# A change to a kernel

A Trainium2 kernel in raw Bass. Each change is traced through the code before it is run; then its result is given, and at the end why.

## The inputs

From the reference program:

~~~python
kernel_name = 'mk_decoder_postln_d2_seqx_r8_577a51'
~~~

The reference program's inputs, by name, type and shape:

~~~text
x: float32 [8, 256, 128]
ctx_1024: float32 [8, 512, 128]
L0_attn_ln_att_g: float32 [128]
L0_attn_ln_att_b: float32 [128]
L0_attn_ln_ffn_g: float32 [128]
L0_attn_ln_ffn_b: float32 [128]
L0_attn_att_time_decay: float32 [128]
L0_attn_att_time_first: float32 [128]
L0_attn_att_mix_k: float32 [128]
L0_attn_att_mix_v: float32 [128]
L0_attn_att_mix_r: float32 [128]
L0_attn_att_wk: float32 [128, 128]
L0_attn_att_wv: float32 [128, 128]
L0_attn_att_wr: float32 [128, 128]
L0_attn_att_wo: float32 [128, 128]
L0_attn_ffn_mix_k: float32 [128]
L0_attn_ffn_mix_r: float32 [128]
L0_attn_ffn_wk: float32 [128, 512]
L0_attn_ffn_wv: float32 [512, 128]
L0_attn_ffn_wr: float32 [128, 128]
L0_xattn_q_w: float32 [128, 128]
L0_xattn_k_w: float32 [128, 128]
L0_xattn_norm_w: float32 [128]
L0_xattn_gate_w: float32 [128, 128]
L0_xattn_gate_b: float32 [128]
L0_ffn_Wr: float32 [8, 128]
L0_ffn_W1: float32 [8, 128, 512]
L0_ffn_b1: float32 [8, 512]
L0_ffn_Wo: float32 [512, 128]
L0_ffn_bo: float32 [128]
L0_ffn_gamma: float32 [128]
L0_ffn_beta: float32 [128]
L1_attn_W_attn: float32 [128, 384]
L1_attn_b_attn: float32 [384]
L1_attn_W_proj: float32 [128, 128]
L1_attn_b_proj: float32 [128]
L1_xattn_Wq: float32 [1024, 128]
L1_xattn_bq: float32 [1024]
L1_xattn_Wk: float32 [1024, 128]
L1_xattn_bk: float32 [1024]
L1_xattn_Wv: float32 [1024, 128]
L1_xattn_bv: float32 [1024]
L1_xattn_Wo: float32 [128, 1024]
L1_ffn_Wr: float32 [128, 8]
L1_ffn_br: float32 [8]
L1_ffn_W1: float32 [8, 128, 512]
L1_ffn_b1: float32 [8, 512]
L1_ffn_W2: float32 [8, 512, 128]
L1_ffn_b2: float32 [8, 128]
~~~

## The kernel

This version passes the check below. Parts that the changes do not touch are left out, as marked.

~~~python
from contextlib import ExitStack
import concourse.bass as bass
from concourse import mybir
F32 = mybir.dt.float32
BF16 = mybir.dt.bfloat16
U32 = mybir.dt.uint32
ALU = mybir.AluOpType
ACT = mybir.ActivationFunctionType
AX = mybir.AxisListType
P = 128
D = 128
BATCH, SEQ, CTX = 8, 256, 512
GROUP = 2
# ... lines 14 to 60 left out
):
    with ExitStack() as stack:
# ... lines 63 to 99 left out
        before = sb("before", [P, P], BF16)
# ... lines 101 to 241 left out
        ps = stack.enter_context(nc.psum_tensor("ps", [P, 8, 512], F32))
# ... lines 243 to 266 left out
        mix_ready, kvr_ps, kvr_ready = semaphore("mix_ready"), semaphore("kvr_ps"), semaphore("kvr_ready")
# ... lines 268 to 291 left out
        far_keys_ready, far_ps, far_ready = (semaphore(n) for n in ("far_keys_ready", "far_ps", "far_ready"))
# ... lines 293 to 331 left out
                       (R_MR, mix_r), (R_FMK, ffn_mix_k), (R_FMR, ffn_mix_r), (R_NORMW, norm_w)):
            first_rows.append((col_rows[row:row + 1, :], one_row(v)))
        N_FIRST = len(first_rows)
        mix_loads = [(wk[:, :], att_wk), (wv[:, :], att_wv), (wr[:, :], att_wr)]
        rec_loads = [
            (col_rows[R_BATT:R_BATT + 2, :], a1_b[0:2 * D].rearrange("(j p) -> j p", p=P)),
            (col_rows[R_BQ:R_BQ + PAIRS, :], x1_bq.rearrange("(j p) -> j p", p=P)),
            (col_rows[R_BK:R_BK + PAIRS, :], x1_bk.rearrange("(j p) -> j p", p=P)),
            (col_rows[R_B1:R_B1 + E * HT, :], m1_b1.rearrange("e (h p) -> (e h) p", p=P)),
            (col_rows[R_B2:R_B2 + E, :], m1_b2),
            (col_rows[R_XBV:R_XBV + PAIRS, :], x1_bv.rearrange("(j p) -> j p", p=P)),
            (wo[:, :], att_wo), (fwk[:, :], ffn_wk), (fwv[:, :, :], half(ffn_wv, D)), (fwr[:, :], ffn_wr),
        ]
        for i, v in enumerate((gate_b, a1_b[2 * D:3 * D], m0_bo, a1_bp, m0_gamma, m0_beta, norm_w)):
            loads.append((rows[0:1, i * D:(i + 1) * D], one_row(v)))
        loads.append((rows[0:1, V_BR:V_BR + E], one_row(m1_br)))
        def col(i):
            return cols[:, i:i + 1]
        weight_turns = [([col_rows[0:N_FIRST, :]], cols[:, 0:N_FIRST]), ([col_rows[:, :]], cols[:, N_FIRST:N_COL])]
        for w in range(4):
            for g in range(0, PAIRS, 4):
                weight_turns.append(([xw_raw[:, w, g + i, :] for i in range(4)], xwT[:, w, g:g + 4, :]))
        weight_turns.append(([gw_raw[:, :]], gwT[:, :]))
        weight_turns.append(([wr0_raw[:, :]], wr0T[:, :]))
        N_TURNS = len(weight_turns)
        broadcast_rows = [(rows[0:1, lo:min(lo + 512, N_ROW)], row_bc[:, lo:min(lo + 512, N_ROW)])
                          for lo in range(0, N_ROW, 512)]
        own_w, past_w = ([kv_more[:, i, w * D:(w + 1) * D] for w in range(3)] for i in range(2))
        N_SETUP = N_TURNS + 2 + len(broadcast_rows)
        SETUP_BANKS = 4
        XT_BANKS = ((0, 0), (0, 7), (0, 2), (0, 2), (0, 2))
        x_v = x.rearrange("(i b) (t p) d -> i p (b t) d", b=GROUP, p=P)
        out_v = out.rearrange("(i b) (t p) d -> i p (b t) d", b=GROUP, p=P)
        ctx_v = ctx_in.rearrange("(i b) (t p) d -> i p (b t) d", b=GROUP, p=P)
        def at(view, it):
            if isinstance(it, int):
                return view[it, :, :, :]
            return view[bass.ds(it, 1), :, :, :].squeeze(0)
        block = stack.enter_context(nc.Block())
        @block.sync
        def _(sp):
            def load_x(it):
                sp.dma_start(X0[:, :, :], at(x_v, it)).then_inc(x_loaded, 16)
            def load_ctx(it):
                sp.dma_start(ctx[:, :, :], at(ctx_v, it)).then_inc(ctx_loaded, 16)
            def store(it):
                sp.wait_ge(out_ready, it * GROUP + GROUP)
                sp.dma_start(at(out_v, it), Y[:, :, :]).then_inc(out_stored, 16)
            load_x(0)
            for dst, src in mix_loads:
                sp.dma_start(dst, src).then_inc(mix_loaded, 16)
            for dst, src in rec_loads:
                sp.dma_start(dst, src).then_inc(rec_loaded, 16)
            for dst, src in loads:
                sp.dma_start(dst, src).then_inc(weights_loaded, 16)
            load_ctx(0)
            sp.dma_start(b1_rest, m0_b1).then_inc(b1_loaded, 16)
            for dst, src in layer_loads:
                sp.dma_start(dst, src).then_inc(layers_loaded, 16)
            sp.wait_ge(b1_split, 1)
            sp.dma_start(b1_parts[E:2 * E, :], b1_mid[:, :]).then_inc(b1_placed, 16)
            sp.dma_start(b1_parts[2 * E:3 * E, :], b1_low[:, :]).then_inc(b1_placed, 16)
            with sp.Fori(0, ITERS - 1) as it:
                sp.wait_ge(o_ps, it * (PAIRS * GROUP) + GROUP)
                load_x(it + 1)
                sp.wait_ge(o_ps, it * (PAIRS * GROUP) + 4 * GROUP)
                load_ctx(it + 1)
                store(it)
            store(ITERS - 1)
            sp.wait_ge(out_stored, 16 * ITERS + 1)
        @block.tensor
        def _(pe):
            def keep_awake(b, count):
                for _ in range(count):
                    pe.transpose(ps[:, b, 2 * P:3 * P], ident[:, :], ident[:, :])
            def turn_seq(src, b, seq):
                for t in range(seq * QT, (seq + 1) * QT):
                    last = pe.transpose(ps[:, b, t * P:(t + 1) * P], src[:, t, :], ident[:, :])
                return last
            def turn(src, b):
# ... lines 412 to 419 stand in the diff
                pe.wait_ge(xT_ready, (it * LAYERS + n - 1) * GROUP + seq + 1)
            def token_major(b, lhs, w):
                for t in range(TT):
                    last = pe.matmul(ps[:, b, t * D:(t + 1) * D], lhs[:, t * P:(t + 1) * P], w, start=True, stop=True)
                return last
            def token_major_seq(b, lhs, w, seq):
                for t in range(seq * QT, (seq + 1) * QT):
                    last = pe.matmul(ps[:, b, t * D:(t + 1) * D], lhs[:, t * P:(t + 1) * P], w, start=True, stop=True)
                return last
            def set_up(n):
                if n >= SETUP_BANKS:
                    pe.wait_ge(wT_sb, n - SETUP_BANKS + 1)
                b, i = n % SETUP_BANKS, n - N_TURNS
                if n < N_TURNS:
                    for g, src in enumerate(weight_turns[n][0]):
                        k = src.shape[0]
                        last = pe.transpose(ps[:, b, g * P:g * P + k], src, ident[0:k, 0:k])
                elif i == 0:
                    last = pe.matmul(ps[:, b, 0:D], qw[:, :], kw[:, :], start=True, stop=True)
                elif n == N_SETUP - 1:
                    pe.wait_ge(cols_ready, 4)
                    for j in range(PAIRS):
                        last = pe.matmul(ps[:, b, 0:D], xbv_wide[:, j, :], xwT[:, 3, j, :], start=(j == 0),
                                         stop=(j == PAIRS - 1))
                else:
                    row = broadcast_rows[i - 1][0]
# ... lines 446 to 451 stand in the diff
                pe.wait_ge(ctx_loaded, n * 16 + 16)
                for g in range(2):
                    for i in range(4):
                        last = pe.transpose(ps[:, b + g, i * P:(i + 1) * P], ctx[:, 4 * g + i, :], ident[:, :])
                    last.then_inc(ctxT_ps, 1)
            def rec_turn(n, k, b):
                for seq in range(GROUP):
                    pe.wait_ge(xhat_ready, n * (2 * GROUP) + (k - 1) * GROUP + seq + 1)
                    last = turn_seq(NHAT, b, seq)
                last.then_inc(hT_ps, 1)
            def rec_project(n, i, b):
                z, w = ((zk, wk), (zv, wv), (zr, wr))[i]
                if i == 0:
                    pe.wait_ge(mix_ready, n * 3 + 1)
                else:
                    pe.wait_ge(vr_mix_ready, n * 2 + i)
                pe.matmul(bank(b), w[:, :], z[:, :, :], start=True, stop=True).then_inc(kvr_ps, 1)
            def rec_attend(n):
                pe.wait_ge(wkv_ready, n + 1)
                token_major(4, rec[:, :, :].rearrange("p b s -> p (b s)"), wo[:, :]).then_inc(att_ps, 1)
            def rec_widen(n, h):
                if h == 0:
                    pe.wait_ge(mix_ready, n * 3 + 2)
                if h == 3:
                    pe.wait_ge(kf_relu, n * HT + 1)
                pe.matmul(bank((6, 7, 5, 6)[h]), fwk[:, h * P:(h + 1) * P], zk[:, :, :], start=True, stop=True)\
                    .then_inc(kf_ps, 1)
            def rec_gate(n):
                pe.wait_ge(mix_ready, n * 3 + 3)
                pe.wait_ge(kf_relu, n * HT + 2)
                token_major(7, zr[:, :, :].rearrange("p b s -> p (b s)"), fwr[:, :]).then_inc(rf_ps, 1)
            def rec_narrow(n, seq):
                pe.wait_ge(kf_ready, n * HT + HT)
                for t in range(seq * QT, (seq + 1) * QT):
                    for h in range(HT):
                        last = pe.matmul(ps[:, 5 + seq, t * D:(t + 1) * D], big2[:, h, t * P:(t + 1) * P],
                                         fwv[:, h, :], start=(h == 0), stop=(h == HT - 1))
                last.then_inc(ffn_ps, 1)
            def first_turn(k):
                pe.wait_ge(xhat_ready, 2 * k - 1)
                turn_seq(NHAT, 5, 0).then_inc(half_turned, 1)
                pe.wait_ge(xhat_ready, 2 * k)
                turn_seq(NHAT, 4, 1).then_inc(hT_ps, 1)
            def first_keys(seq):
                if seq == 0:
                    pe.wait_ge(half_ready, 1)
                    pe.wait_ge(mix_ready, 1)
                else:
                    pe.wait_ge(hT_ready, 1)
                o = ps[:, 6 + seq, seq * SEQ:(seq + 1) * SEQ]
                pe.matmul(o, own_w[0], hT[:, seq, 1:SEQ + 1], start=True, stop=False)
                return pe.matmul(o, past_w[0], hT[:, seq, 0:SEQ], start=False, stop=True)
            def first_project(w, b):
                pe.wait_ge(vr_mix_ready, w)
                pe.matmul(bank(b), own_w[w], hT[:, :, 1:SEQ + 1], start=True, stop=False)
                pe.matmul(bank(b), past_w[w], hT[:, :, 0:SEQ], start=False, stop=True).then_inc(kvr_ps, 1)
            def first_recurrent(n):
                first_turn(1)
                first_keys(0).then_inc(half_key_ps, 1)
                first_keys(1).then_inc(kvr_ps, 1)
                first_project(1, 5)
# ... lines 513 to 521 stand in the diff
                turn_ctx(n, 2)
                for seq in range(GROUP):
                    pe.wait_ge(ctxT_ready, n * 2 + seq + 1)
# ... lines 525 to 530 stand in the diff
                rec_narrow(n, 0)
                rec_narrow(n, 1)
                project_v(5, 3, 1)
                pe.wait_ge(consts_ready, 1)
            def memory(it):
                for seq in range(GROUP):
                    project_k(6, 1 + seq, seq)
                turn_x(it, 1)
                for seq in range(GROUP):
                    project_v(6, 4 + seq, seq)
# ... lines 541 to 546 stand in the diff
                last.then_inc(nT_ps, 1)
                pe.wait_ge(qp_ready, it + 1)
                def context_logits(t):
                    b, base = t // QT, 2 * (t % 2)
                    pe.matmul(bank(base), qpT[:, t * P:(t + 1) * P], ctxT[:, b * CTX:(b + 1) * CTX], start=True, stop=True)
                def own_logits(t):
                    b, tq, base = t // QT, t % QT, 2 * (t % 2)
                    nk = (tq + 1) * P
                    q = qpT[:, t * P:(t + 1) * P]
                    k0 = b * SEQ + nk - P
                    if tq:
                        pe.matmul(ps[:, base + 1, 0:nk - P], q, nT[:, b * SEQ:k0], start=True, stop=True)
                    pe.matmul(ps[:, base + 1, nk - P:nk], ident_bf[:, :], causal[:, :], start=True, stop=False)
                    pe.matmul(ps[:, base + 1, nk - P:nk], q, nT[:, k0:k0 + P], start=False, stop=True)\
                        .then_inc(lg_ps, 1)
                def turn_probs(t):
                    pe.wait_ge(lg_exp, it * TT + t + 1)
                    if t == 0:
                        values_read(it, 6, 1)
                    lo = 0 if t == TT - 1 else 4 * 512
                    for k in range(KT + t % QT + 1):
                        last = pe.transpose(psf[:, lo + k * P:lo + (k + 1) * P],
                                            prob[:, t % 2, k * P:(k + 1) * P], ident[:, :])
                    last.then_inc(pT_ps, 1)
                def values(t):
                    b, tq = t // QT, t % QT
                    if t == 0:
                        pe.wait_ge(ntok_ready, it + 1)
                    if t == QT:
                        pe.wait_ge(gate_sum, it + 1)
                    pe.wait_ge(pT_ready, it * TT + t + 1)
                    n = KT + tq + 1
                    for k in range(n):
                        v = ctx[:, b * KT + k, :] if k < KT else nTok[:, b * QT + k - KT, :]
                        last = pe.matmul(ps[:, 6 + b, t * D:(t + 1) * D], probT[:, t // (TT - 1), k * P:(k + 1) * P], v,
                                         start=(k == 0), stop=(k == n - 1))
                    return last
                context_logits(0)
                context_logits(1)
                pe.wait_ge(nT_ready, it + 1)
                own_logits(0)
                own_logits(1)
                turned_x_read(it, 1)
                token_major(7, XT, gwT[:, :]).then_inc(gate_ps, 1)
                for t in range(TT):
                    if t < TT - 1:
                        turn_probs(t)
                    if t + 2 < TT:
                        context_logits(t + 2)
                        own_logits(t + 2)
                    if t == TT - 2:
                        turn_probs(TT - 1)
                    last = values(t)
                    if t % QT == QT - 1:
                        last.then_inc(av_ps, 1)
                project_k(7, 2, 0)
                project_k(7, 3, 1)
                project_v(7, 4, 0)
                project_v(7, 5, 1)
                project_k(0, 1, 0)
            def mixture_top1(it):
                turn_x(it, 2)
                keys_read(it, 7, 0)
                project_k(0, 2, 1)
                turned_x_read(it, 2, 0)
                keys_read(it, 0, 0)
                for t in range(TT):
                    if t == QT:
                        turned_x_read(it, 2, 1)
                    last = pe.matmul(ps[:, 1, t * E:(t + 1) * E], XT[:, t * P:(t + 1) * P], wr0T[:, :],
                                     start=True, stop=True)
                last.then_inc(route_ps, 1)
                values_read(it, 7, 1)
                project_v(0, 5, 0)
                project_v(0, 6, 1)
                project_k(2, 7, 0)
                keys_read(it, 0, 1)
                pe.wait_ge(onehot_ready, it + 1)
                for t in range(TT):
                    last = pe.transpose(ps[0:PARTS * E, 2, t * P:(t + 1) * P], onehot[:, t, :], ident[:, :])
# ... lines 627 to 684 left out
            def sparse_attention(it):
                turn_x(it, 3)
# ... lines 687 to 699 left out
                last.then_inc(qkv_ps, 1)
                token_major(7, XT, wattn[:, 2 * D:3 * D]).then_inc(qkv_ps, 1)
                def far_scores_of():
                    pe.wait_ge(far_keys_ready, it + 1)
                    for b in range(GROUP):
                        t = b * QT + 1
                        last = pe.matmul(ps[:, 4, b * P:(b + 1) * P], qT[:, t * P:(t + 1) * P], far_keys[:, b, :],
                                         start=True, stop=True)
                    last.then_inc(far_ps, 1)
                def mask_scores(u):
                    if u >= 2:
                        pe.wait_ge(s_arg, it * UNITS + u - 1)
                    for s in (2 * (u % 2), 2 * (u % 2) + 1):
                        pe.matmul(bank(s), ident_bf[:, :], causal[:, :].unsqueeze(1).to_broadcast([P, QUAD, P]),
                                  start=True, stop=False)
                def scores(u):
                    n = u // 2
                    t = SP_ORDER[n]
                    if n == 0:
                        pe.wait_ge(km_first, it + 1)
                    else:
                        pe.wait_ge(km_ready, it * (TT - 1) + n)
                    for s in (2 * (u % 2), 2 * (u % 2) + 1):
                        r = slice(s * SW, (s + 1) * SW)
                        last = pe.matmul(bank(s), qT[r, t * P:(t + 1) * P],
                                         km[n % 2][r, :], start=False, stop=True)
                    last.then_inc(s_ps, 1)
                def turn_probs(u):
                    pe.wait_ge(s_exp, it * UNITS + u + 1)
                    if u:
                        pe.wait_ge(sT_ready, it * UNITS + u)
                    else:
                        pe.wait_ge(far_ready, it + 1)
                    for i in range(2 * QUAD):
                        for w in range(2):
                            r = slice(w * DK, (w + 1) * DK)
                            last = pe.transpose(ps[:, 4 + w, i * DK:(i + 1) * DK], SP_[u % 2][r, i, :], ident[r, r])
                    last.then_inc(sT_ps, 1)
                def turn_far(n):
                    b = SP_ORDER[n] // QT
                    pe.wait_ge(g_exp, it * GROUP + b + 1)
                    values_bank_read(n)
                    pe.transpose(ps[:, 6 + n % 2, 2 * P:3 * P], G[:, b, :], ident[:, :]).then_inc(gT_ps, 1)
                def values_bank_read(n):
                    if n >= 2:
                        pe.wait_ge(oT_ready, it * TT + n - 1)
                    else:
                        pe.wait_ge(v_ready, it + 1)
                def values(n, parts=(0, P)):
                    t = SP_ORDER[n]
                    b, far, o = t // QT, t % QT == 1, 6 + n % 2
                    pe.wait_ge(sT_ready, it * UNITS + 2 * n + 2)
                    if n == 0:
                        pe.wait_ge(vq_ready, it + 1)
                    values_bank_read(n)
                    if far:
                        pe.wait_ge(gT_ready, it * GROUP + b + 1)
                    for c in parts:
                        for i in range(QUAD):
                            for s in range(STRIPS):
                                r = slice(s * SW, (s + 1) * SW)
                                moving = by_half(sp_turned[2 * n + s // 2])[:, :, (s % 2) * QUAD + i, :]
                                last = pe.matmul(ps[r, o, c:c + P], quad_ones[:, i, :] if c else VQ[i][:, t, r], moving,
                                                 start=(i == 0), stop=(i == QUAD - 1 and not far))
                        if far:
                            last = pe.matmul(ps[:, o, c:c + P],
                                             head_ones[:, :, :].rearrange("p h c -> p (h c)") if c else Vg[:, b, :],
                                             GT[:, b, :], start=False, stop=True)
                    if P in parts:
                        last.then_inc(so_ps, 1)
                def project(seq):
                    pe.wait_ge(oT_ready, it * TT + (seq + 1) * QT)
                    if seq == 0:
                        pe.wait_ge(s_arg, it * UNITS + UNITS - 1)
                    token_major_seq(1 + seq, qT, wproj[:, :], seq).then_inc(proj_ps, 1)
                pe.wait_ge(qk_ready, it * 2 + 2)
                def masked_scores(u):
                    mask_scores(u)
                    scores(u)
                masked_scores(0)
# ... lines 780 to 785 stand in the diff
                masked_scores(4)
                values(0)
                turn_probs(2)
                masked_scores(5)
                turn_probs(3)
                turn_far(1)
                masked_scores(6)
                turn_probs(4)
                masked_scores(7)
                turn_probs(5)
                values(1)
                turn_probs(6)
                turn_far(2)
                values(2, (0,))
                turn_probs(7)
                values(2, (P,))
                project(0)
                values(3)
                pe.wait_ge(s_arg, it * UNITS + UNITS)
                project_v(2, 3, 1)
                project(1)
                project_k(2, 4, 1)
                project_k(3, 5, 1)
                project_v(2, 7, 0)
            def cross_attention(it, more_groups=True):
                turn_x(it, 4)
                def scores(j, t):
                    if t == 0:
                        pe.wait_ge(q_ready, it * PAIRS + j + 1)
                    for h in range(2):
                        r = slice(h * DK, (h + 1) * DK)
                        pe.matmul(bank(2 * (t % 2) + h), QTs[r, j % 2, t * P:(t + 1) * P], keys_of(j, t // QT)[r, :],
                                  start=True, stop=True).then_inc(c_ps, 1)
                def turn_probs(j, t):
                    for h in range(2):
                        pe.wait_ge(c_exp, it * (NS * PAIRS) + j * NS + 2 * t + h + 1)
                        if h == 0:
                            if t == 0 and j >= 2:
                                pe.wait_ge(wo_added, it * (PAIRS - 1) + j - 1)
                            if t or j:
                                pe.wait_ge(cT_even, it * (TT * PAIRS) + j * TT + t)
                                pe.wait_ge(cT_odd, it * (TT * PAIRS) + j * TT + t)
                            else:
                                keys_read(it, 3, 1)
                        for k in range(KT):
                            for u in range(2):
                                r = slice(u * DK, (u + 1) * DK)
                                o = (h * KT + k) * DK
                                last = pe.transpose(ps[:, 4 + u, o:o + DK], cprob[r, 2 * (t % 2) + h, k * P:(k + 1) * P],
                                                    ident[r, r])
                        last.then_inc(cT_ps, 1)
                def turned_read(j, n):
                    for copied in (cT_even, cT_odd):
                        pe.wait_ge(copied, it * (TT * PAIRS) + j * TT + n)
                def values(j, seq):
                    if seq:
                        pe.wait_ge(context_ready, it * (PAIRS * GROUP) + j * GROUP + 1)
                    elif j:
                        pe.wait_ge(context_ready, it * (PAIRS * GROUP) + j * GROUP)
                    turned_read(j, (seq + 1) * QT)
                    for k in range(KT):
                        for h in range(2):
                            r = slice(h * DK, (h + 1) * DK)
                            o = (h * KT + k) * DK
                            last = pe.matmul(ps[r, 6, seq * SEQ:(seq + 1) * SEQ], values_of(j, seq)[:, k, r],
                                             cprobT[:, :, o:o + DK], start=(k == 0), stop=(k == KT - 1))
                    last.then_inc(o_ps, 1)
                def project_out(j, seqs, b):
                    pe.wait_ge(context_ready, it * (PAIRS * GROUP) + j * GROUP + seqs[-1] + 1)
                    for t in range(seqs[0] * QT, (seqs[-1] + 1) * QT):
                        for h in range(2):
                            r = slice(h * DK, (h + 1) * DK)
                            last = pe.matmul(ps[:, b + h, t * D:(t + 1) * D], CTs[r, j % 2, t * P:(t + 1) * P],
                                             xwT[r, 3, j, :], start=True, stop=True)
                    last.then_inc(wo_ps, 1)
                def queries_read(j):
                    pe.wait_ge(q_ready, it * PAIRS + j + 1)
                def beside_turns(j, t):
                    if t == 2 and j == PAIRS - 1:
                        project_out(j - 1, range(GROUP), 0)
                    if t == 3 and j == PAIRS - 1:
                        project_out(j, [0], 2)
                def beside_scores(j, t):
                    if t == 1 and j == 0:
                        queries_read(0)
                        project_q(it, 1, 7)
                    if t == 2 and j == 2 and more_groups:
                        queries_read(3)
                        rec_turn(it + 1, 1, 7)
                    if t == 2 and j in (3, 4) and more_groups:
                        queries_read(j + 1)
                        rec_project(it + 1, j - 3, 7)
                    if t == 3 and 0 < j < PAIRS - 1:
                        turned_read(j, TT)
                        project_out(j - 1, range(GROUP), 4)
                    if t == 3 and j + 2 < PAIRS:
                        queries_read(j + 1)
                        if j == 2 and more_groups:
                            pe.wait_ge(hT_ready, (it + 1) * 2 + 1)
                        if j in (3, 4) and more_groups:
                            pe.wait_ge(kvr_ready, (it + 1) * 3 + j - 2)
                        project_q(it, j + 2, 7)
                    if t == 3 and j == 6 and more_groups:
                        queries_read(7)
                        rec_project(it + 1, 2, 7)
                values_read(it, 2, 0)
                for seq in range(GROUP):
                    turned_x_read(it, 4, seq)
                    r = slice(seq * SEQ, (seq + 1) * SEQ)
                    last = pe.matmul(ps[:, 7, r], xwT[:, 0, 0, :], XT[:, r], start=True, stop=True)
                last.then_inc(q_ps, 1)
                project_v(3, 6, 1)
                keys_read(it, 0, 1)
                scores(0, 0)
                values_read(it, 3, 1)
                scores(0, 1)
                for j in range(PAIRS):
                    for t in range(TT):
                        turn_probs(j, t)
                        beside_turns(j, t)
                        if t + 2 < TT:
                            scores(j, t + 2)
                        elif j + 1 < PAIRS:
                            scores(j + 1, t + 2 - TT)
                        beside_scores(j, t)
                        if t % QT == QT - 1:
                            values(j, t // QT)
# ... lines 913 to 919 stand in the diff
                    last = pe.matmul(ps[:, 1, t * E:(t + 1) * E], XT[:, t * P:(t + 1) * P], wr1[:, :],
                                     start=True, stop=True)
                last.then_inc(r1_ps, 1)
                if more:
                    turn_ctx(it + 1, 5)
                    for seq in range(GROUP):
                        pe.wait_ge(ctxT_ready, (it + 1) * 2 + seq + 1)
                        project_k(5, 3 + seq, seq)
                else:
                    keep_awake(6, 32)
                pe.wait_ge(two_hot, it + 1)
                for t in range(TT):
                    o = ps[:, 2, t * E:(t + 1) * E]
                    if t % QT:
                        pe.matmul(o, ones_bf[:, :], A_bf[:, t - 1, :], start=True, stop=False)
                    last = pe.matmul(o, before[:, :], A_bf[:, t, :], start=(t % QT == 0), stop=True)
                last.then_inc(pos_ps, 1)
                if more:
                    for seq in range(GROUP):
                        project_v(5, seq, seq)
                    keys_read(it + 1, 5, 1)
                else:
                    keep_awake(6, 18)
                pe.wait_ge(disp_ready, it + 1)
                for b in range(GROUP):
                    for tq in range(QT):
                        t = b * QT + tq
                        last = pe.matmul(ps[:, 3 + b, 0:SLOTS], X[:, t, :], disp[:, t, :], start=(tq == 0),
                                         stop=(tq == QT - 1))
                    last.then_inc(xb_ps, 1)
                def turn_comb():
                    pe.wait_ge(comb_ready, it + 1)
                    if more:
                        pe.wait_ge(kvr_ready, (it + 1) * 3 + 3)
                    for k in range(SB):
                        for t in range(TT):
                            n = min(P, SLOTS - k * P)
                            last = pe.transpose(ps[0:n, 5 + k, t * P:(t + 1) * P], comb[:, t, k * P:k * P + n],
                                                ident[:, :])
                    last.then_inc(combT_ps, 1)
                pe.wait_ge(xb_ready, it * GROUP + GROUP)
                W = GROUP * CAP
                def up(e):
                    for h in range(HT):
                        last = pe.matmul(ps[:, e % 2, h * W:(h + 1) * W], w1b[:, e, h * P:(h + 1) * P],
                                         xb[:, :, e * CAP:(e + 1) * CAP], start=True, stop=True)
                    last.then_inc(hid_ps, 1)
                def down(e):
                    pe.wait_ge(hid_ready, it * E + e + 1)
                    if e >= 2:
                        pe.wait_ge(y_ready, it * E + e - 1)
                    for h in range(HT):
                        last = pe.matmul(ps[:, 2 + e % 2, 0:W], w2b[:, e, h, :], hid[:, e % 2, h, :],
                                         start=(h == 0), stop=(h == HT - 1))
                    last.then_inc(y_ps, 1)
                if more:
                    values_read(it + 1, 5, 1)
                up(0)
                for e in range(E):
                    if e + 1 < E:
                        up(e + 1)
                    if more and e == 0:
                        rec_attend(it + 1)
                    down(e)
                    if e == 0:
                        turn_comb()
                    if more and e == 1:
                        pe.wait_ge(combT_ready, it + 1)
                        rec_turn(it + 1, 2, 5)
                    if more and 3 <= e < 3 + HT // 2:
                        rec_widen(it + 1, 2 * (e - 3))
                        rec_widen(it + 1, 2 * (e - 3) + 1)
                    if more and e == 5:
                        rec_gate(it + 1)
                    if more and e == 6:
                        rec_narrow(it + 1, 0)
                if more:
                    rec_narrow(it + 1, 1)
                pe.wait_ge(y_ready, it * E + E)
                for b in range(GROUP):
# ... lines 1000 to 1026 left out
        def _(act):
# ... lines 1028 to 1057 left out
            def rec_projected(n, i, b):
                act.wait_ge(kvr_ps, n * 3 + i + 1)
                copy((kS, vS)[i][:, :, :], seqs(b)).then_inc(kvr_ready, 1)
# ... lines 1061 to 1067 left out
            def rec_receptance(n, b):
                act.wait_ge(kvr_ps, n * 3 + 3)
                act.activation(rS[:, :, :], seqs(b), ACT.Sigmoid).then_inc(kvr_ready, 1)
# ... lines 1071 to 1083 left out
            def first_recurrent(n):
# ... lines 1085 to 1088 left out
                first_key(1).then_inc(kvr_ready, 1)
# ... lines 1090 to 1338 left out
        def _(pool):
# ... lines 1340 to 1428 left out
            def rec_numerator_gated(n):
                pool.drain()
                pool.wait_ge(kvr_ready, n * 3 + 3)
# ... lines 1432 to 1518 left out
        def _(dve):
# ... lines 1520 to 1572 left out
            def rec_running_max(n):
                dve.wait_ge(kvr_ready, n * 3 + 1)
# ... lines 1575 to 1654 left out
            def first_recurrent(n):
                dve.wait_ge(half_key_ready, 1)
                first_max(0)
                dve.wait_ge(kvr_ready, 1)
# ... lines 1659 to 1667 left out
                dve.wait_ge(kvr_ready, 2)
# ... lines 1669 to 2012 left out
~~~

## The check

Each version is built for the chip and then run in the instruction-level simulator with its race detector on. The run must end, and the outputs must be finite and agree with the reference within bounds. A version can fail by a data race, a semaphore race, a deadlock, NaN or inf, wrong values, a read of memory that it has not written, or a refusal by the build. The simulator fills memory that was never written with NaN and refuses most reads of bytes that still belong to an earlier tile. The race detector takes semaphore waits and drains, with what follows from them, as order. Queue order serves between TensorE's matmuls and transposes, except in the row-tile case below; on another engine it does not order a compute instruction's write after an earlier compute instruction's read, whatever the distance. It also counts as data races, when nothing orders them, two engines on one PSUM bank and 32-partition quadrant, reads included; two matmuls from different row tiles of one tiling mode into one bank and quadrant; and two Pool instructions in which different Q7 cores both read or both write the same 16 partitions, the cores being counted from each operand's start partition. A wait on an engine's compute instruction covers its earlier compute instructions. Most reads of SBUF or PSUM bytes last written under another tensor's name are refused, padding included.

## Change 1, to the kernel above

~~~diff
--- before.py
+++ after.py
@@ -412,8 +412,10 @@
                 for seq in range(GROUP):
                     last = turn_seq(src, b, seq)
                 return last
-            def turn_x(it, n):
-                for seq in range(GROUP):
+            def turn_x(it, n, between=0):
+                for seq in range(GROUP):
+                    if seq:
+                        keep_awake(6, between)
                     pe.wait_ge(layer_done, it * (LAYERS * GROUP) + (n - 1) * GROUP + seq + 1)
                     turn_seq(X, XT_BANKS[n - 1][seq], seq).then_inc(xT_ps, 1)
             def turned_x_read(it, n, seq=GROUP - 1):
@@ -446,6 +448,7 @@
                     last = pe.matmul(ps[:, b, 0:row.shape[1]], ones[0:1, :], row, start=True, stop=True)
                 last.then_inc(wT_ps, 1)
             pe.wait_ge(ident_ready, 1)
+            keep_awake(5, 20)
             pe.wait_ge(rows_loaded, 16 * len(first_rows))
             set_up(0)
             def turn_ctx(n, b):
@@ -513,9 +516,12 @@
                 first_project(2, 4)
                 pe.wait_ge(rec_loaded, 16 * len(rec_loads))
                 set_up(1)
+                pe.wait_ge(kvr_ready, 2)
+                keep_awake(5, 26)
                 pe.wait_ge(weights_loaded, 16 * len(loads))
                 for i in range(2, N_SETUP - 1):
                     set_up(i)
+                keep_awake(5, 14)
                 rec_attend(n)
                 set_up(N_SETUP - 1)
                 pe.wait_ge(wT_sb, N_SETUP)
@@ -525,6 +531,7 @@
                     project_k(5, seq, seq)
                 first_turn(2)
                 project_v(5, 2, 0)
+                keep_awake(3, 8)
                 for h in range(HT):
                     rec_widen(n, h)
                 rec_gate(n)
@@ -541,6 +548,7 @@
                 keys_read(it, 6, 1)
                 pe.wait_ge(xw_ready, it + 1)
                 pe.matmul(bank(3), qk_fold[:, :], OT[:, :], start=True, stop=True).then_inc(qp_ps, 1)
+                keep_awake(1, 8)
                 for seq in range(GROUP):
                     pe.wait_ge(nhat_ready, it * GROUP + seq + 1)
                     last = turn_seq(NHAT, 1, seq)
@@ -780,6 +788,7 @@
                 masked_scores(1)
                 far_scores_of()
                 masked_scores(2)
+                keep_awake(4, 7)
                 turn_probs(0)
                 masked_scores(3)
                 turn_probs(1)
@@ -913,7 +922,8 @@
                 project_out(PAIRS - 1, [1], 4)
                 keep_awake(6, 34)
             def mixture_top2(it, more=True):
-                turn_x(it, 5)
+                turn_x(it, 5, between=4)
+                keep_awake(6, 3)
                 for t in range(TT):
                     if t % QT == 0:
                         turned_x_read(it, 5, t // QT)
~~~

### Trace

1. Hunks in order.
(a) `turn_x` gains `between=0` and, when `seq` is 1, calls `keep_awake(6, between)`: bank 6, columns 256:384.
(b) `keep_awake(5, 20)` after `ident_ready`: bank 5.
(c) `first_recurrent`: a new `pe.wait_ge(kvr_ready, 2)`, `keep_awake(5, 26)`, then `keep_awake(5, 14)` before `rec_attend(n)`.
(d) `keep_awake(3, 8)` after `project_v(5, 2, 0)`: bank 3.
(e) `memory`: `keep_awake(1, 8)` after the `qp_ps` matmul: bank 1.
(f) `sparse_attention`: `keep_awake(4, 7)` between `masked_scores(2)` and `turn_probs(0)`: bank 4.
(g) `mixture_top2`: `between=4` and `keep_awake(6, 3)`.

2. What a filler does. `pe.transpose(ps[:, b, 2 * P:3 * P], ident[:, :], ident[:, :])` writes 128 partitions, so all four quadrants of bank `b`. It has no wait and no increment. Operands are SBUF in, PSUM out, the same call as the existing `keep_awake(6, 34)`, so it is legal. The PSUM page says a collision is counted per bank and quadrant, disjoint columns included. So each filler needs every other engine to be finished with the whole bank, not just with columns 256:384. It also clears the bank's written bits, which hurts only a group open in that bank.

3. Hunk (a) and (g), bank 6. Does any engine still read bank 6? Its last user is `values(7, 1)`, which writes `ps[r, 6, 256:512]`; the reader signals `context_ready`. `project_out(PAIRS - 1, [1], 4)` waits `it*16 + 14 + 1 + 1 = it*16 + 16`, the last value of the iteration. The existing `keep_awake(6, 34)` follows. `turn_x(it, 5)` writes banks 0 and 2, so nothing gives bank 6 a new reader before `turn_comb` writes bank 6. The other `turn_x` calls pass `between=0`, an empty loop. That `context_ready` wait closes it.

4. Hunk (b), bank 5 at the start. `ident` has been waited for by `pe.wait_ge(ident_ready, 1)`. Set-up uses banks `n % 4`, 0 to 3, and the first real write of bank 5 is `turn_seq(NHAT, 5, 0)`, later on the same queue. No other engine has a PE result in bank 5 to read yet.

5. Hunk (c). Bank 5 holds the values from `first_project(1, 5)`, which increments `kvr_ps`. PE order is keys (`kvr_ps` 1), values (2), receptance in bank 4 (3). `kvr_ready` gets its first increment from `first_key(1).then_inc(kvr_ready, 1)`. Is the second the value copy? The ScalarE lines of `first_recurrent` that follow are left out. The steady state runs k, v, r: `rec_projected` for 0 and 1, and the gated numerator waits for 3. VectorE in `first_recurrent` waits for 1, then for 2. So value 2 most plausibly means bank 5 is read. The earlier `half_turned` data in bank 5 was already cleared by `half_ready` in `first_keys(0)`.

6. Could the new wait deadlock? The producers need `vr_mix_ready` and the matmuls issued before the wait; `set_up(1)` is before it too. VectorE already waits for 2 there. Nothing printed makes the value copy depend on `set_up(2)` or later. The second filler, 14 transposes, finds bank 5 untouched since, as set-up uses 0 to 3 only.

7. Hunk (d), bank 3. `turn_ctx(n, 2)` writes banks 2 and 3, one `ctxT_ps` increment each. The loop after it waits `ctxT_ready` up to `n*2 + 2`, which is both copies. Set-up's uses of bank 3 end by `pe.wait_ge(wT_sb, N_SETUP)`. The projections between are in banks 0, 1 and 2, `first_turn(2)` in 5 and 4. Closed by the `ctxT_ready` wait for 2.

8. Hunk (e), bank 1. On the first trip, set-up's bank 1 is finished by `wT_sb`. On a later trip the previous `mixture_top2` used bank 1 for router logits (`two_hot` waited) and for `up(7)`, whose reader gives `hid_ready`, waited for at `it*E + 8` in `down(7)`. The combining matmuls after `pe.wait_ge(y_ready, it * E + E)` are in lines left out, so their banks are unseen. If one is bank 1, its read has to be covered by a wait ahead of the filler, such as `layer_done`, `keys_read` or `xw_ready`, not by `nhat_ready`, which the filler now precedes. The printed lines do not decide this.

9. Hunk (f), bank 4. The queue now reads:
`masked_scores(0)`, `masked_scores(1)`, `far_scores_of()`, `masked_scores(2)`, `keep_awake(4, 7)`, `turn_probs(0)`.
`far_scores_of` writes `ps[:, 4, b * P:(b + 1) * P]` for `b` 0 and 1, columns 0:256, and ends `last.then_inc(far_ps, 1)`. Another engine then reads bank 4 and signals `far_ready`.
The place where PE learns of that read is in `turn_probs(0)`: `pe.wait_ge(far_ready, it + 1)`, taken because `turn_probs` writes bank 4. The filler is issued before that wait.

10. Does `masked_scores(2)` give the order instead? With `u = 2` its waits are `s_arg` at `it*UNITS + 1` and, with `n = 1`, `km_ready` at `it*3 + 1`. `s_arg` 1 belongs to unit 0, whose `s_ps` increment precedes `far_scores_of` on the PE queue; it can be met without the far read. `km_ready` speaks of the second masked key tile, which has no data need for the far scores. Either could cover the read only if its engine did the far read first, or had by then waited for it, directly or through another engine, in lines left out. Neither names bank 4. On the printed waits, nothing orders the seven writes after the far read, on trip 0 as on the last trip.

11. What the overlap would look like. Columns 256:384 are not those read, 0:256, so values in the simulator need not change, and `turn_probs(0)` overwrites later. But a TensorE write and another engine's read in bank 4, all quadrants, unordered, is the collision counted as a data race.

12. Weighing. Steps 3, 4 and 7 close on printed waits; steps 5, 6 and 8 lean on unseen lines and look sound or undecided. Step 9 is the fault: a bank 4 filler ahead of `far_ready`. No hang or wrong value was found. The forecast is a race report in `sparse_attention`, with some doubt for an unseen order of the far read before `s_arg` or `km_ready`.

Verdict before the run: it fails with a data race (chance of passing: 27 in 100).

### Result

The version failed with a data race.

~~~text
PsumBankConflict: PSUM bank conflict (core 0): PE WRITE(ps) and the earlier Activation READ(ps) both use PSUM bank 4, partitions 0-31, and nothing orders them: the earlier instruction is Activation instruction #105 and engine PE is only synchronized with Activation instructions through #104.
Prior Instruction I-8255 : ACT Activation wait:S[far_ps]>=R[Activation_tmp_8118] out=[dt.float32@o_max_set+129:[[514, 128], [257, 2], [1, 128]]] in=[dt.float32@ps_set+2048:[[4096, 128], [1, 256]], 0, 1, 0] func=ActivationFunctionType.Copy  update:S[far_ready]++1
Current Instruction I-653 :  PE Matmult out=[dt.float32@ps_set+2304:[[4096, 128], [1, 128]]] in=[dt.float32@ident_set:[[128, 128], [1, 128]], dt.float32@ident_set:[[128, 128], [1, 128]]] start_tensor_calc=True stop_tensor_calc=True is_transpose=True tile_size=(128, 128) tile_position=(0, 0) 
~~~

## Trying a fix

Step 9 found this fault. The prior instruction is the Activation copy of bank 4, columns 0:256, which increments `far_ready`; the PE write at 2304, column 256 of bank 4, is the `keep_awake(4, 7)` filler. PE knows Activation only through #104, and the read is #105.

~~~diff
--- before.py
+++ after.py
@@ -789,4 +789,5 @@
                 far_scores_of()
                 masked_scores(2)
+                pe.wait_ge(far_ready, it + 1)
                 keep_awake(4, 7)
                 turn_probs(0)
~~~

The wait for `far_ready` at `it + 1` puts all seven writes after the copy. `turn_probs(0)` already takes the same wait with no PE work for others in between, so no new deadlock is expected. The remaining risk is a hidden second fault: the bank 1 filler in `memory` on later trips and the `kvr_ready` count of 2 rest on left-out lines. Chance of passing: 80 in 100.

The patched version passed the check.

The run confirms that the wait closes the bank 4 race and that no second fault shows in the simulator; the patched version was not run on a chip. The patch cures the fault and keeps all seven fillers. It gives up only their overlap with the far-score copy. They could also stand inside `turn_probs`, for `u` of 0, after its own `far_ready` wait. The order of the other hunks on left-out lines is not proven one by one.

## Why change 1 failed

The rule that decides the case is in the Trainium skill's PSUM page: two engines on one bank and quadrant at once collide, disjoint columns included. TensorE therefore has to know that the reader is finished with the whole bank.

Before the change, the first TensorE write to bank 4 after the far scores stood in `turn_probs(0)`, behind `pe.wait_ge(far_ready, it + 1)`. A chip would be harmed if the two overlapped: the same page measures `PSUM_COLLISION`, status 1004, and mostly wrong data for the colliding reader.

The trace in hindsight. The forecast was right, and step 9 decided it. Step 10 left open whether `s_arg` or `km_ready` covered the read through unseen lines, which is also the doubt in step 12; the message settles that neither did.

Step 3 says that nothing gives bank 6 a new reader before `turn_comb`, which is false: with `more`, `turn_ctx(it + 1, 5)` writes banks 5 and 6 before it, and PE waits for `ctxT_ready` afterwards. The conclusion of the step stands, because the bank 6 fillers of hunks (a) and (g) are issued ahead of that call.

Step 5 took the meaning of the second `kvr_ready` increment from left-out lines, and step 8 left bank 1 undecided. The patched version keeps both fillers and passes, which clears them in the simulator.

To carry over. When a filler matmul or transpose is added to a TensorE queue, find the wait by which TensorE learns that every earlier read or write by another engine in that PSUM bank, in the quadrants the filler writes, has finished, and check that the filler stands after it, whatever columns it writes.
